# A change to a kernel

A Trainium2 kernel in raw Bass. Each change is traced through the code before it is run; then its result is given, and at the end why.

## The inputs

From the reference program:

~~~python
kernel_name = 'mk_adaln_d2_jaxref_r8_0104d7'
~~~

The reference program's inputs, by name, type and shape:

~~~text
L0_attn_x: float32 [8, 512, 128]
L0_attn_Wqkv: float32 [128, 384]
L0_attn_Wproj: float32 [128, 128]
L0_attn_bproj: float32 [128]
L0_attn_alpha: float32 [16]
L0_attn_beta: float32 [16]
L0_attn_gamma: float32 [16]
L0_attn_A: float32 [4, 16, 16]
L0_attn_Wphi1: float32 [4, 16, 8]
L0_attn_bphi1: float32 [4, 8]
L0_attn_Wphi2: float32 [4, 8, 2]
L0_attn_bphi2: float32 [4, 2]
L0_attn_Wpsi1: float32 [4, 16, 16]
L0_attn_bpsi1: float32 [4, 16]
L0_attn_ln_g: float32 [4, 16]
L0_attn_ln_b: float32 [4, 16]
L0_attn_Wpsi2: float32 [4, 16, 2]
L0_attn_bpsi2: float32 [4, 2]
L0_attn_mixing: float32 [4]
L0_attn_temp_scale: float32 []
L0_ffn_router_kernel_DE: float32 [128, 8]
L0_ffn_kernel_gating_EDF: float32 [8, 128, 256]
L0_ffn_kernel_up_EDF: float32 [8, 128, 256]
L0_ffn_kernel_down_EFD: float32 [8, 256, 128]
L0_c: float32 [8, 128]
L0_wmod: float32 [128, 768]
L1_attn_w_qkv: float32 [384, 128]
L1_attn_w_out: float32 [128, 128]
L1_attn_b_out: float32 [128]
L1_ffn_router_w: float32 [32, 128]
L1_ffn_router_bias: float32 [32]
L1_ffn_gate_w: float32 [32, 128, 128]
L1_ffn_up_w: float32 [32, 128, 128]
L1_ffn_down_w: float32 [32, 128, 128]
L1_ffn_sgate_w: float32 [512, 128]
L1_ffn_sup_w: float32 [512, 128]
L1_ffn_sdown_w: float32 [128, 512]
L1_c: float32 [8, 128]
L1_wmod: float32 [128, 768]
~~~

## The kernel

This version passes the check below. Parts that the changes do not touch are left out, as marked.

~~~python
from contextlib import ExitStack
import concourse.bass as bass
from concourse import mybir
F32 = mybir.dt.float32
F32R = mybir.dt.float32r
U32 = mybir.dt.uint32
ALU = mybir.AluOpType
ACT = mybir.ActivationFunctionType
AX = mybir.AxisListType
P = 128
NH = 16
HD = P // NH
HG = 4
NG = NH // HG
TOK = 512
NT = TOK // P
TEMPERATURE = 0.72
EPS = 1e-5
EXPERTS = [8, 32]
PER_EXPERT = [2, 1]
SHARED = [0, 4]
TOPK = [2, 4]
CHUNKS = [EXPERTS[l] * PER_EXPERT[l] + SHARED[l] for l in range(2)]
SHIFT_ROWS = 2
COPY0 = 8
M_SA, M_CA, M_GA, M_GAB, M_SB, M_CB, M_GB, M_PER = 0, 1, 2, 3, 4, 5, 6, 7
M_VAL = 14
M_COLS = 16
GT = NT * HG
NS = NG * GT
TLAG = GT + 6
PV_LAG = [2, 3]
P_TILES = 8
KZ_SLOTS = 3
Q_SLOT = [0, 1, 2, 0]
CHUNK_STEP = [4, 2]
CHUNK0 = 16
LAGS = [{"gate": 0, "silu": 1, "wide": 1, "weigh": 2, "up": 2, "hidden": 3, "down": 5},
        {"gate": 0, "silu": 1, "wide": 1, "weigh": 2, "up": 1, "hidden": 2, "down": 3}]
LAST_SLOT = 97
X_KINDS = ("mean1", "centre1", "var1", "rstd1", "norm1", "h_hi", "h_lo", "route_mm", "route1", "route2", "route3",
           "route4", "route5", "route_exp", "route_exp2", "w_tr", "w_hi", "w_lo", "gate", "silu", "wide", "weigh", "up", "hidden",
           "down", "result")
C_ID, C_ONES = 0, 128
C_LOQ, C_LOK, C_LOS, C_LOW, C_ONE2 = 256, 257, 258, 259, 260
C_HEAD = 264
C_RQ, C_RK = 280, 296
C_RT = 312
C_BM = 440
C_IOTA = 504
C_SEL = 536
C_COLS = 568
K_WQ, K_WK, K_P1, K_P2, K_A, K_PS1, K_PS2 = 0, 128, 256, 288, 296, 360, 424
K_BP1, K_BP2, K_BS1, K_G, K_B, K_BS2, K_MIX, K_TEMP, K_GAMMA = 432, 433, 434, 435, 436, 437, 438, 439, 440
K_BO = 441
K_C = 443
K_COLS = 459
A_Q, A_K, A_V, A_O, A_COLS = 0, 512, 1024, 1152, 1280
def kernel_body(nc, xT, attw, alpha, beta, modw, consts, kaw, ffg, ffu, ffd0, ffg1, ffu1, ffd1,
                                 router0, router1, rbias, outT):
    NB = xT.shape[0]
    ctx = ExitStack()
    with ctx:
        def sb(name, shape, dt=F32):
            return ctx.enter_context(nc.sbuf_tensor(name, shape, dt))
        def sem(name):
            return ctx.enter_context(nc.semaphore(name))
        x1T = nc.dram_tensor("x1T", [NB, P, TOK], F32, kind="Internal").ap()
        ps = ctx.enter_context(nc.psum_tensor("ps", [P, 8, TOK], F32))
        B_S = [[0, 1], [0]]
        B_ST, B_PV, B_MISC, B_ACC = 2, 4, 5, 7
        B_G, B_U = [6, 1], [6, 6]
        cst = sb("cst", [P, C_COLS])
        ident = cst[:, C_ID:C_ID + P]
        ones = cst[:, C_ONES:C_ONES + P]
        selr = sb("selr", [P, 32], F32R)
        aw = sb("aw", [P, A_COLS])
        bet = sb("bet", [P, NH])
        rw = [sb(f"rw{l}", [P, EXPERTS[l]]) for l in range(2)]
        rb = sb("rb", [P, EXPERTS[1]])
        MC = max(CHUNKS)
        whi = sb("whi", [P, 2, MC, P], F32R)
        wlo = sb("wlo", [P, 2, MC, P], F32R)
        wdn = sb("wdn", [P, MC, P])
# ... lines 85 to 92 left out
        kd = sb("kd", [P, 2, NB, NH])
        xn = sb("xn", [P, TOK])
        xa = sb("xa", [P, TOK])
        xe = sb("xe", [P, TOK])
        xc = sb("xc", [P, TOK])
        sq = sb("sq", [P, TOK])
        h = sb("h", [P, TOK])
        hhi = sb("hhi", [P, TOK], F32R)
        hlo = sb("hlo", [P, TOK], F32R)
        wst = sb("wst", [P, TOK], F32R)
        ebuf = sb("ebuf", [P, 4, TOK])
        sil, hid = ebuf[:, 0:2, :], ebuf[:, 2:4, :]
        h1 = ebuf[:, 3, :]
        pr = sb("pr", [P, P_TILES, TOK])
        stage = pr[:, :, :].rearrange("p a c -> p (a c)")
        alph = stage[:, 3 * TOK:4 * TOK]
# ... lines 109 to 126 left out
        r2 = sb("r2", [P, NT])
# ... lines 128 to 132 left out
        wd = sb("wd", [P, NT, P])
        c_in = sem("c_in")
        w_in = sem("w_in")
        g_in = sem("g_in")
# ... lines 137 to 139 left out
        pdve = sem("pdve")
# ... lines 141 to 152 left out
        N_CONST = 9
# ... lines 154 to 156 left out
        D_HM, D_KD, D_QK, D_AX, D_PS, D_SQ, D_LNG, D_TERM, D_ALL = (
            PRE["hm"], PRE["kd"], PRE["qk"], PRE["ax"], PRE["psi"], PRE["sq"], PRE["lng"], PRE["term"], PRE["all"])
        def sems(l):
            names = ("xn_in xa_in x_out mbnr mbar mbxr mom0 cent0 sqd0 logv0 rstd0 norm0 hr0 "
                     "mom1 cent1 sqd1 logv1 rstd1 norm1 hr1 stk_mm stk_t stk_r kzr s_mm s_red "
                     "sh_b sh_c sh_mm sh_t sh_r sh_q st_mm p_r pv o_c o_tr o_rc o_n a_tr a_ev proj xa1 xa2 "
                     "hhir hlor rt_mm rt_d rt_e w_c w_tr w_t w_r wb g_mm u_mm sil_r a_r t_r h_r dn xf").split()
            if l == 1:
                names += ["sq_p", "y_p", "ln_p", "e_r", "l_r"]
            return {n: sem(f"{n}{l}") for n in names}
        S = [sems(0), sems(1)]
        wsp = sem("wsp")
        wspd = sem("wspd")
        wstg = [sem(f"wstg{n}") for n in range(4)]
        ffw = [(ffg, ffu, ffd0), (ffg1, ffu1, ffd1)]
        PIECE = 4
        def pieces(l):
            return [(m, c0, min(PIECE, CHUNKS[l] - c0)) for m in range(2) for c0 in range(0, CHUNKS[l], PIECE)]
        def split_count(l, n):
            return l * len(pieces(0)) + n
        def staged(n):
            return ebuf[:, n % 4, :]
        srcx = [xT, x1T]
        dstx = [x1T, outT]
        STK = [("k", 0), ("q", 0), ("v", 0)] + [(w, t) for t in range(1, NG) for w in "kq"]
        STK_K = [STK.index(("k", t)) for t in range(NG)]
        STK_Q = [STK.index(("q", t)) for t in range(NG)]
        SPLITS = [n for n, (w, _) in enumerate(STK) if w != "v"]
        def at(b, per, k):
            reg, off = b
            return off * per + k if reg is None else reg * per + (off * per + k)
        def index(b):
            reg, off = b
            return off if reg is None else reg + off
        def is_batch(b, k):
            return b[0] is None and b[1] == k
        def wait(eng, semaphore, value):
            if not isinstance(value, int) or value > 0:
                eng.wait_ge(semaphore, value)
        def slots(l, attention, experts, following, weights):
            EC, NCH, STEP = EXPERTS[l] * PER_EXPERT[l], CHUNKS[l], CHUNK_STEP[l]
            for g in range(LAST_SLOT + 1):
                chunk = {kind: (g - CHUNK0 - lag) // STEP for kind, lag in LAGS[l].items()
                         if experts and g >= CHUNK0 + lag and (g - CHUNK0 - lag) % STEP == 0
                         and (g - CHUNK0 - lag) // STEP < NCH}
                u = g - TLAG
                if attention:
                    for t in range(NG):
                        if t >= 1 and g == GT * t - 9:
                            yield "k_hi", t
                        if t >= 1 and g == GT * t - 7:
                            yield "q_hi", t
                        if g == GT * t + 19:
# ... lines 210 to 212 left out
                    if g == 95:
                        yield "a_copy", 0
                if following and g in (87, 89):
                    yield "k_hi" if g == 87 else "q_hi", 0
                if experts and g == 17:
                    yield "w_hi", 0
                if "silu" in chunk:
                    yield "silu", chunk["silu"]
                if attention:
                    if l == 1 and 1 <= u <= NS:
                        yield "cubic", u - 1
                    if g < NS:
                        yield "score", g
                    if 0 <= u < NS:
                        yield "turned", u
                    if l == 1 and u >= 3 and u % 2 and (u - 3) // 2 < NS // 2:
                        yield "recip", (u - 3) // 2
                if weights and g >= 3 and (g - 3) % 4 == 0 and (g - 3) // 4 < len(pieces(l)):
                    yield "split", (g - 3) // 4
                if "weigh" in chunk and chunk["weigh"] < EC:
                    yield "weigh", chunk["weigh"]
                if "hidden" in chunk:
                    yield "hidden", chunk["hidden"]
                v = u - 5 - l
                if attention and v >= 0 and v % 4 == 0 and v // 4 < NG * NT:
                    yield "pv", v // 4
# ... lines 239 to 256 left out
                        yield "k_lo" if g == 87 else "q_lo", 0
                    if g == 93:
                        yield "v_copy", 0
                if experts:
                    for slot, kind in ((1, "centre1"), (5, "rstd1"), (6, "norm1"), (7, "h_hi"), (8, "h_lo"),
                                       (11, "route1"), (12, "route_exp"), (12, "route2"), (13, "route3"),
                                       (14, "route4"), (15, "route_exp2"), (15, "route5"), (17, "w_lo"),
                                       (CHUNK0 + STEP * (NCH - 1) + LAGS[l]["down"] + 2, "result")):
                        if g == slot:
                            yield kind, 0
                if attention and g == 97:
                    yield "add", 0
                if attention:
                    for t in range(NG):
                        if t >= 1 and g == GT * t - 10:
                            yield "k_mm", t
                        if t >= 1 and g == GT * t - 8:
                            yield "q_mm", t
                        if g == GT * t + 18:
# ... lines 276 to 284 left out
                        if g == slot:
                            yield kind, 0
                if experts:
                    for slot, kind in ((0, "mean1"), (4, "var1"), (10, "route_mm"), (16, "w_tr")):
                        if g == slot:
                            yield kind, 0
                if "wide" in chunk and chunk["wide"] < EC:
                    yield "wide", chunk["wide"]
                for kind in ("down", "gate", "up"):
                    if kind in chunk:
                        yield kind, chunk[kind]
        N_KINDS = ("mean0", "centre0", "var0", "rstd0", "norm0")
        def phases(eng, emit, before):
            def phase(l, attention, experts, following, weights=False):
                for kind, n in slots(l, attention, experts, following, weights):
                    first = n == 0 and kind in ("k_mm", "k_hi", "k_lo", "q_mm", "q_hi", "q_lo", "v_mm", "v_copy")
                    if first or kind in N_KINDS:
                        ln, b = following
                    elif kind in X_KINDS:
                        ln, b = l, experts
                    else:
                        ln, b = l, attention
                    emit(ln, kind, n, b)
            phase(0, None, None, (0, (None, 0)))
            for l in range(2):
                phase(l, (None, 0), None, (l, (None, 1)), True)
                before(l, (None, 1))
                with eng.Fori(1, NB - 1) as i:
                    before(l, (i, 0))
                    phase(l, (i, 0), (i, -1), (l, (i, 1)))
                before(l, (None, NB - 1))
                phase(l, (None, NB - 1), (None, NB - 2), None)
                phase(l, None, (None, NB - 1), (1, (None, 0)) if l == 0 else None)
        @block.sync
        def _(sp):
            sp.dma_start(cst[:, :], consts).then_inc(c_in, 16)
            sp.dma_start(kw, kaw).then_inc(c_in, 16)
            for l in range(2):
                sp.dma_start(stage[:, l * 768:(l + 1) * 768], modw[l]).then_inc(c_in, 16)
            sp.dma_start(aw[:, :], attw[0]).then_inc(c_in, 16)
            sp.dma_start(alph, alpha.partition_broadcast(P)).then_inc(c_in, 16)
            sp.dma_start(bet[:, :], beta.partition_broadcast(P)).then_inc(c_in, 16)
            sp.dma_start(rw[0][:, :], router0).then_inc(c_in, 16)
            sp.dma_start(rw[1][:, :], router1).then_inc(c_in, 16)
            sp.dma_start(rb[:, :], rbias.partition_broadcast(P)).then_inc(w_in, 16)
            sp.dma_start(xn[:, :], xT[0, :, :]).then_inc(px_in, 16)
            with sp.Fori(1, NB) as i:
                sp.wait_ge(lcent, i)
                sp.dma_start(xn[:, :], xT[i, :, :]).then_inc(px_in, 16)
            sp.wait_ge(lcent, NB)
            def load_next(l, b):
                wait(sp, S[l]["cent0"], at(b, 1, 0))
                if l == 1:
                    sp.wait_ge(S[0]["x_out"], at(b, 16, 16))
                    sp.wait_ge(S[0]["cent0"], NB)
                sp.dma_start(xn[:, :], srcx[l][index(b), :, :]).then_inc(S[l]["xn_in"], 16)
            def load_attention(l, b):
                wait(sp, S[l]["xa1"], at(b, 1, 0))
                if l == 1:
                    sp.wait_ge(S[0]["x_out"], at(b, 16, 16))
                    sp.wait_ge(S[0]["xa1"], NB)
                sp.dma_start(xa[:, :], srcx[l][index(b), :, :]).then_inc(S[l]["xa_in"], 16)
            def store(l, b):
                sp.wait_ge(S[l]["xf"], at(b, 1, 1))
                sp.dma_start(dstx[l][index(b), :, :], xe[:, :]).then_inc(S[l]["x_out"], 16)
            load_next(0, (None, 0))
            for l in range(2):
                s = S[l]
                if l == 0:
                    sp.wait_ge(pdve, D_ALL)
                load_attention(l, (None, 0))
                load_next(l, (None, 1))
                if l == 1:
                    sp.wait_ge(S[0]["dn"], NB * CHUNKS[0])
                    sp.wait_ge(S[0]["h_r"], NB * CHUNKS[0])
                for n, (m, c0, k) in enumerate(pieces(l)):
                    if n >= 4:
                        sp.wait_ge(wsp, split_count(l, n - 3))
                        sp.wait_ge(wspd, split_count(l, n - 3))
                    sp.dma_start(staged(n), ffw[l][m][:, c0 * P:(c0 + k) * P]).then_inc(wstg[n % 4], 16)
                    if n == 3:
                        sp.dma_start(wdn[:, 0:CHUNKS[l], :].rearrange("p a b -> p (a b)"), ffw[l][2]).then_inc(g_in, 16)
                with sp.Fori(1, NB - 1) as i:
                    load_attention(l, (i, 0))
                    load_next(l, (i, 1))
                    store(l, (i, -1))
                load_attention(l, (None, NB - 1))
                store(l, (None, NB - 2))
                if l == 0:
                    sp.wait_ge(s["proj"], NB)
                    sp.dma_start(aw[:, :], attw[1]).then_inc(w_in, 16)
                    load_next(1, (None, 0))
                store(l, (None, NB - 1))
                sp.wait_ge(s["x_out"], NB * 16)
        @block.gpsimd
        def _(pool):
            s0 = nc.gpsimd.memset(kz[:, :, :, :].bitcast(F32).rearrange("p a b c -> p (a b c)"), 0.0)
            s0.then_inc(zero_p, 1)
            nc.gpsimd.memset(vx[:, :, :, :], 0.0).then_inc(zero_p, 1)
            pool.wait_ge(zero_p, 2)
            nc.gpsimd.memset(vx[:, :, :, HD:HD + 1], 1.0).then_inc(ones_set, 1)
            nc.gpsimd.memset(shc[:, :, :], 0.0).then_inc(ones_set, 1)
            nc.gpsimd.memset(wd[:, :, :], 0.0).then_inc(ones_set, 1)
            def emit(l, kind, n, b):
                s = S[l]
                if kind == "k_lo":
                    wait(pool, s["sh_q"], at(b, 4, max(n - 1, 0)))
                    pool.wait_ge(s["stk_r"], at(b, 9, STK_K[n] + 1))
                    wait(pool, s["st_mm"], at(b, NS, GT if n == KZ_SLOTS else 0))
                    pool.nop(nofuse=True)
                    for j in range(HG):
                        q = slice(32 * j, 32 * j + 32)
                        nc.gpsimd.tensor_copy(kz[q, n % KZ_SLOTS, j, :], kst[q, n % 2, :]).then_inc(s["kzr"], 1)
                elif kind == "shift_lo":
                    pool.wait_ge(s["kzr"], at(b, 16, 4 * min(n + 2, NG)))
                    pool.wait_ge(s["sh_r"], at(b, 4, n + 1))
                    q = Q_SLOT[n]
                    nc.gpsimd.tensor_tensor(qst[:, q, :], qst[:, q, :].bitcast(F32), shr[:, :].bitcast(F32),
                                            ALU.add).then_inc(s["sh_q"], 1)
            phases(pool, emit, lambda l, b: None)
        @block.tensor
        def _(pe):
            mm = nc.tensor.matmul
            pe.wait_ge(c_in, 16 * N_CONST)
            pe.wait_ge(pact, ACT_SILU)
            for l in range(2):
# ... lines 411 to 414 left out
            def moments(i):
                pe.wait_ge(px_in, i * 16 + 16)
                wait(pe, lcent, i)
                mm(ps[:, 6, :], ones, xn[:, :], start=True, stop=True).then_inc(lmean, 1)
                pe.wait_ge(lsq, i + 1)
                wait(pe, llog, i)
                mm(ps[:, 7, :], ones, sq[:, :], start=True, stop=True).then_inc(lvar, 1)
            moments(0)
            with pe.Fori(1, NB) as i:
                moments(i)
            pe.wait_ge(pdve, D_HM)
            mm(ps[:, 1, 0:NB], kw[:, K_WQ:K_WQ + P], hsum[:, :], start=True, stop=True)
            mm(ps[:, 1, NB:2 * NB], kw[:, K_WK:K_WK + P], hsum[:, :], start=True, stop=True).then_inc(ppe, 1)
            pe.wait_ge(pdve, D_KD)
            for n, c in enumerate((C_RQ, C_RK)):
                last = mm(ps[0:16, 2, 0:P], cst[:, c:c + 16], kd[:, n, :, :].rearrange("p a b -> p (a b)"),
                          start=(n == 0), stop=(n == 1))
            last.then_inc(ppe, 1)
            pe.wait_ge(pdve, D_QK)
            mm(ps[0:32, 3, 0:P], kw[0:16, K_P1:K_P1 + 32], kt[0:16, 0, :], start=True, stop=True).then_inc(ppe, 1)
            mm(ps[0:64, 4, 0:P], kw[0:16, K_A:K_A + 64], kt[0:16, 0, :], start=True, stop=True).then_inc(ppe, 1)
            pe.wait_ge(pdve, D_AX)
            mm(ps[0:64, 5, 0:P], kw[0:64, K_PS1:K_PS1 + 64], kt[0:64, 1, :], start=True, stop=True).then_inc(ppe, 1)
# ... lines 438 to 449 left out
            def take(semaphore, value):
                wait(pe, *misc)
                misc[:] = [semaphore, value]
            def emit(l, kind, n, b):
                s = S[l]
                E, NCH = EXPERTS[l], CHUNKS[l]
                EC = E * PER_EXPERT[l]
# ... lines 457 to 527 left out
                elif kind == "proj":
                    take(s["xa1"], at(b, 1, 1))
                    mm(m, aw[:, A_O:A_O + P], o[:, :], start=True, stop=True).then_inc(s["proj"], 1)
                elif kind == "route_mm":
                    pe.wait_ge(s["hr1"], at(b, 1, 1))
                    take(s["rt_d"], at(b, RT_N[l], 1))
                    for q in range(NT):
                        last = mm(m[:, q * E:(q + 1) * E], h1[:, q * P:(q + 1) * P], rw[l][:, :],
                                  start=True, stop=True)
                    last.then_inc(s["rt_mm"], 1)
                elif kind == "w_tr":
                    pe.wait_ge(s["w_c"], at(b, 1, 1))
                    take(s["w_r"], at(b, 1, 1))
                    for q in range(NT):
                        last = nc.tensor.transpose(m[:, q * P:(q + 1) * P], wd[:, q, :], ident)
                    last.then_inc(s["w_tr"], 1)
                elif kind == "wide":
                    if n == 0:
                        pe.wait_ge(s["w_r"], at(b, 1, 1))
                    take(s["t_r"], at(b, EC, n + 1))
                    e = n // PER_EXPERT[l]
                    mm(m, selr[:, e:e + 1].to_broadcast([P, P]), wst[:, :], start=True, stop=True)\
                        .then_inc(s["wb"], 1)
                elif kind in ("gate", "up"):
                    g = kind == "gate"
                    if g and n == 0:
                        pe.wait_ge(s["hhir"], at(b, 1, 1))
                        pe.wait_ge(s["hlor"], at(b, 1, 1))
                    if l == 0 and not g:
                        pe.wait_ge(s["a_r"], at(b, NCH, n + 1))
                    elif n >= 1:
                        pe.wait_ge(s["a_r" if l == 1 and g else "h_r"], at(b, NCH, n))
                    bank = ps[:, B_G[l] if g else B_U[l], :]
                    w = 0 if g else 1
                    mm(bank, wlo[:, w, n, :], hhi[:, :], start=True, stop=False)
                    mm(bank, whi[:, w, n, :], hlo[:, :], start=False, stop=False)
                    mm(bank, whi[:, w, n, :], hhi[:, :], start=False, stop=True).then_inc(s["g_mm" if g else "u_mm"], 1)
                elif kind == "down":
                    pe.wait_ge(s["h_r"], at(b, NCH, n + 1))
                    mm(ps[:, B_ACC, :], wdn[:, n, :], hid[:, n % 2, :], start=(n == 0), stop=(n == NCH - 1))\
                        .then_inc(s["dn"], 1)
            def before(l, b):
                misc[:] = [S[l]["xa1"], at(b, 1, 0)]
                if is_batch(b, 1):
                    pe.wait_ge(wsp, split_count(l, len(pieces(l))))
                    pe.wait_ge(wspd, split_count(l, len(pieces(l))))
                    pe.wait_ge(g_in, 16 * (l + 1))
            pe.wait_ge(pdve, D_ALL)
            phases(pe, emit, before)
        @block.scalar
        def _(act):
# ... lines 579 to 606 left out
            def emit(l, kind, n, b):
                s = S[l]
                E, NCH = EXPERTS[l], CHUNKS[l]
# ... lines 610 to 647 left out
                elif kind == "sums":
# ... lines 649 to 651 left out
                    else:
                        wait(act, s["proj"], at(b, 1, 0))
                    nc.scalar.activation(o[:, :], ps[:, B_PV, :], ACT.Copy).then_inc(s["o_c"], 1)
                elif kind == "a_copy":
                    act.wait_ge(s["a_tr"], at(b, 1, 1))
# ... lines 657 to 660 left out
                    else:
                        nc.scalar.activation(o[:, :], m, ACT.Copy).then_inc(s["a_ev"], 1)
                elif kind == "split":
                    w, c0, k = pieces(l)[n]
                    act.wait_ge(wstg[n % 4], 16 * (split_count(l, n) // 4) + 16)
                    nc.scalar.activation(whi[:, w, c0:c0 + k, :].rearrange("p a b -> p (a b)"), staged(n),
                                         ACT.Copy).then_inc(wsp, 1)
                elif kind == "h_hi":
                    act.wait_ge(s["norm1"], at(b, 1, 1))
                    act.wait_ge(s["mbxr"], at(b, 1, 1))
                    o0 = l * M_PER + M_SB
                    nc.scalar.activation(hhi[:, :], xc[:, :], ACT.Identity, scale=mbx[:, o0 + 1:o0 + 2],
                                         bias=mbx[:, o0:o0 + 1]).then_inc(s["hhir"], 1)
                elif kind == "route_exp" or (kind == "route_exp2" and l == 0):
                    act.wait_ge(s["rt_d"], at(b, RT_N[l], RT_EXP if kind == "route_exp" else RT_EXP2))
                    nc.scalar.activation(ex[:, :, 0:E], lg[:, :, 0:E], ACT.Exp).then_inc(s["rt_e"], 1)
                elif kind == "w_hi":
                    act.wait_ge(s["w_tr"], at(b, 1, 1))
                    nc.scalar.activation(wst[:, :], m, ACT.Copy, scale=cst[:, C_LOW:C_LOW + 1]).then_inc(s["w_t"], 1)
                elif kind == "gate":
                    act.wait_ge(s["g_mm"], at(b, NCH, n + 1))
                    if n >= 2:
                        act.wait_ge(s["h_r"], at(b, NCH, n - 1))
                    v = sil[:, n % 2, :]
                    if l == 0:
                        nc.scalar.activation(v, ps[:, B_G[l], :], ACT.Tanh, scale=0.5).then_inc(s["sil_r"], 1)
                    else:
                        nc.scalar.activation(v, ps[:, B_G[l], :], ACT.Exp, scale=-1.0).then_inc(s["e_r"], 1)
                        act.wait_ge(s["e_r"], at(b, NCH, n + 1))
                        nc.scalar.activation(v, v, ACT.Ln, bias=1.0).then_inc(s["l_r"], 1)
                        act.wait_ge(s["l_r"], at(b, NCH, n + 1))
                        nc.scalar.activation(v, v, ACT.Exp, scale=-1.0).then_inc(s["sil_r"], 1)
            act.wait_ge(pdve, D_ALL)
            phases(act, emit, lambda l, b: None)
        @block.vector
        def _(dve):
            ve = nc.vector
            count = [0]
            def link(ins, name=None):
                count[0] += 1
                ins.then_inc(pdve, 1)
                dve.wait_ge(pdve, count[0])
                if name:
                    assert PRE[name] == count[0], (name, count[0])
            dve.wait_ge(c_in, 16 * N_CONST)
            link(ve.tensor_copy(selr[:, :], cst[:, C_SEL:C_SEL + 32]))
            link(ve.scalar_tensor_tensor(out=aw[:, A_Q:A_Q + 512], in0=aw[:, A_Q:A_Q + 512],
                                         scalar=float(HD) ** -0.5 / TEMPERATURE, in1=alph,
                                         op0=ALU.mult, op1=ALU.mult))
            dve.wait_ge(pact, ACT_ABS)
            for l in range(2):
                mp = ps[:, 0, l * 6 * NB:(l + 1) * 6 * NB].rearrange("p (a b) -> p b a", a=6)
# ... lines 713 to 723 left out
            def normed(i):
                dve.wait_ge(lmean, i + 1)
                wait(dve, lh, 2 * i)
                ve.tensor_tensor(xc[:, :], xn[:, :], ps[:, 6, :], ALU.subtract).then_inc(lcent, 1)
                ve.tensor_copy(mba[:, 0:M_VAL], modb[:, bass.ds(i, 1), 0:M_VAL].rearrange("p a b -> p (a b)")).then_inc(lh, 1)
                dve.wait_ge(lcent, i + 1)
                dve.wait_ge(lrs, i + 1)
                ve.tensor_tensor(xc[:, :], xc[:, :], sq[:, :], ALU.mult).then_inc(lnorm, 1)
                dve.wait_ge(lnorm, i + 1)
                dve.wait_ge(lh, 2 * i + 1)
# ... lines 734 to 741 left out
            link(ve.tensor_scalar(hsum[:, :], hsum[:, :], 1.0 / TOK, None, ALU.mult), "hm")
# ... lines 743 to 749 left out
            link(ve.tensor_copy(kt[0:16, 0, :], ps[0:16, 2, 0:P]), "qk")
            dve.wait_ge(ppe, PE_AX)
            link(ve.tensor_copy(kt[0:64, 1, :], ps[0:64, 4, 0:P]), "ax")
            dve.wait_ge(ppe, PE_PS)
            link(ve.tensor_scalar(kt[0:64, 2, :], ps[0:64, 5, 0:P], kw[0:64, K_BS1:K_BS1 + 1], None, ALU.add), "psi")
            dve.wait_ge(ppe, PE_MU)
            link(ve.tensor_tensor(kt[0:64, 3, :], kt[0:64, 2, :], ps[0:64, 4, 0:P], ALU.subtract))
            link(ve.tensor_tensor(kt[0:64, 4, :], kt[0:64, 3, :], kt[0:64, 3, :], ALU.mult), "sq")
# ... lines 758 to 775 left out
            def rt(s, l, b, step, ins):
                ins.then_inc(s["rt_d"], 1)
                dve.wait_ge(s["rt_d"], at(b, RT_N[l], step))
            def emit(l, kind, n, b):
                s = S[l]
                E, NCH = EXPERTS[l], CHUNKS[l]
                EC = E * PER_EXPERT[l]
                m = ps[:, B_MISC, :]
                def bc(t):
                    return t.unsqueeze(2).to_broadcast([P, NT, E])
                le, ee, re, me = lg[:, :, 0:E], ex[:, :, 0:E], rsc[:, :, 0:E], msk[:, :, 0:E]
                K = TOPK[l]
# ... lines 788 to 816 left out
                    ve.tensor_tensor(hlo[:, :], h1, hhi[:, :].bitcast(F32), ALU.subtract).then_inc(s["hlor"], 1)
# ... lines 818 to 928 left out
                elif kind == "route5":
                    if l == 0:
                        dve.wait_ge(s["rt_e"], at(b, 2, 2))
                        rt(s, l, b, 13, ve.tensor_tensor(re, ee, me, ALU.mult))
                    rt(s, l, b, 14 - l, ve.tensor_reduce(r1[:, :], re, AX.X, ALU.add))
                    if l == 0:
                        rt(s, l, b, 15, ve.tensor_scalar(r1[:, :], r1[:, :], 2.0, None, ALU.mult))
                    else:
                        rt(s, l, b, 14, ve.tensor_scalar(r1[:, :], r1[:, :], 1e-12, None, ALU.max))
                    rt(s, l, b, RT_N[l], ve.reciprocal(r2[:, :], r1[:, :]))
                    for r in range(2):
                        last = ve.tensor_tensor(wd[:, :, 32 * r:32 * r + E], re, bc(r2[:, :]), ALU.mult)
                    last.then_inc(s["w_c"], 1)
                elif kind == "w_lo":
                    dve.wait_ge(s["w_t"], at(b, 1, 1))
                    ve.tensor_tensor(wst[:, :], m, wst[:, :].bitcast(F32), ALU.subtract).then_inc(s["w_r"], 1)
                elif kind == "silu":
                    dve.wait_ge(s["sil_r"], at(b, NCH, n + 1))
                    v = sil[:, n % 2, :]
                    if l == 0:
                        ve.scalar_tensor_tensor(out=v, in0=v, scalar=1.0, in1=ps[:, B_G[l], :], op0=ALU.add,
                                                op1=ALU.mult).then_inc(s["a_r"], 1)
                    else:
                        ve.tensor_tensor(v, v, ps[:, B_G[l], :], ALU.mult).then_inc(s["a_r"], 1)
                elif kind == "weigh":
                    v = sil[:, n % 2, :]
                    dve.wait_ge(s["a_r"], at(b, NCH, n + 1))
                    dve.wait_ge(s["wb"], at(b, EC, n + 1))
                    ve.tensor_tensor(v, v, m, ALU.mult).then_inc(s["t_r"], 1)
                elif kind == "hidden":
                    v = sil[:, n % 2, :]
                    if n < EC:
                        dve.wait_ge(s["t_r"], at(b, EC, n + 1))
                    else:
                        dve.wait_ge(s["a_r"], at(b, NCH, n + 1))
                    dve.wait_ge(s["u_mm"], at(b, NCH, n + 1))
                    if n >= 2:
                        dve.wait_ge(s["dn"], at(b, NCH, n - 1))
                    ve.tensor_tensor(hid[:, n % 2, :], v, ps[:, B_U[l], :], ALU.mult).then_inc(s["h_r"], 1)
                elif kind == "result":
                    dve.wait_ge(s["dn"], at(b, NCH, NCH))
                    g0 = l * M_PER + M_GB
                    ve.scalar_tensor_tensor(out=xe[:, :], in0=ps[:, B_ACC, :], scalar=mbx[:, g0:g0 + 1],
                                            in1=xe[:, :], op0=ALU.mult, op1=ALU.add).then_inc(s["xf"], 1)
            phases(dve, emit, lambda l, b: None)
RT_N = [16, 15]
RT_EXP = 3
RT_EXP2 = 12
PRE = {"hm": 25, "kd": 27, "qk": 28, "ax": 29, "psi": 30, "sq": 32, "lng": 34, "term": 37, "all": 40}
def layouts(np, d):
    z = {}
    x = d["L0_attn_x"]
    z["xT"] = x.transpose(0, 2, 1)
    def stack(w):
        s = np.zeros((P, NG, HG, 32), np.float32)
        v = w.reshape(P, NG, HG, HD)
        for r in range(3):
            s[:, :, :, COPY0 + HD * r:COPY0 + HD * (r + 1)] = v
        return s.reshape(P, 512)
# ... lines 988 to 1020 left out
    T = 4
# ... lines 1022 to 1053 left out
def kernel(**inputs):
# ... lines 1055 to 1061 left out
    for name, v in z.items():
        v = _np.ascontiguousarray(v)
        arrays[f"in_{name}"] = v
        args[name] = nc.dram_tensor(f"in_{name}", v.shape, _mybir.dt.from_np(v.dtype), kind="ExternalInput").ap()
    out = nc.dram_tensor("out_T", z["xT"].shape, _mybir.dt.float32, kind="ExternalOutput").ap()
# ... lines 1067 to 1070 left out
~~~

## The check

Each version is built for the chip and then run in the instruction-level simulator with its race detector on. The run must end, and the outputs must be finite and agree with the reference within bounds. A version can fail by a data race, a semaphore race, a deadlock, NaN or inf, wrong values, a read of memory that it has not written, or a refusal by the build. The simulator fills memory that was never written with NaN and refuses most reads of bytes that still belong to an earlier tile.

## Change 1, to the kernel above

~~~diff
--- before.py
+++ after.py
@@ -34,12 +34,12 @@
 KZ_SLOTS = 3
 Q_SLOT = [0, 1, 2, 0]
 CHUNK_STEP = [4, 2]
-CHUNK0 = 16
-LAGS = [{"gate": 0, "silu": 1, "wide": 1, "weigh": 2, "up": 2, "hidden": 3, "down": 5},
-        {"gate": 0, "silu": 1, "wide": 1, "weigh": 2, "up": 1, "hidden": 2, "down": 3}]
+CHUNK0 = 18
+LAGS = [{"spread": 0, "gate": 0, "silu": 1, "weigh": 1, "up": 2, "hidden": 3, "down": 5},
+        {"spread": 0, "gate": 0, "silu": 1, "weigh": 1, "up": 2, "hidden": 3, "down": 4}]
 LAST_SLOT = 97
 X_KINDS = ("mean1", "centre1", "var1", "rstd1", "norm1", "h_hi", "h_lo", "route_mm", "route1", "route2", "route3",
-           "route4", "route5", "route_exp", "route_exp2", "w_tr", "w_hi", "w_lo", "gate", "silu", "wide", "weigh", "up", "hidden",
+           "route4", "route5", "route_exp", "route_exp2", "w_tr", "w_hi", "spread", "gate", "silu", "weigh", "up", "hidden",
            "down", "result")
 C_ID, C_ONES = 0, 128
 C_LOQ, C_LOK, C_LOS, C_LOW, C_ONE2 = 256, 257, 258, 259, 260
@@ -65,6 +65,7 @@
             return ctx.enter_context(nc.sbuf_tensor(name, shape, dt))
         def sem(name):
             return ctx.enter_context(nc.semaphore(name))
+        w_rows = nc.dram_tensor("w_rows", [2, NB, max(EXPERTS), TOK], F32, kind="Internal").ap()
         x1T = nc.dram_tensor("x1T", [NB, P, TOK], F32, kind="Internal").ap()
         ps = ctx.enter_context(nc.psum_tensor("ps", [P, 8, TOK], F32))
         B_S = [[0, 1], [0]]
@@ -73,7 +74,6 @@
         cst = sb("cst", [P, C_COLS])
         ident = cst[:, C_ID:C_ID + P]
         ones = cst[:, C_ONES:C_ONES + P]
-        selr = sb("selr", [P, 32], F32R)
         aw = sb("aw", [P, A_COLS])
         bet = sb("bet", [P, NH])
         rw = [sb(f"rw{l}", [P, EXPERTS[l]]) for l in range(2)]
@@ -99,7 +99,8 @@
         h = sb("h", [P, TOK])
         hhi = sb("hhi", [P, TOK], F32R)
         hlo = sb("hlo", [P, TOK], F32R)
-        wst = sb("wst", [P, TOK], F32R)
+        wt = sb("wt", [32, TOK])
+        wbr = sb("wbr", [P, 2, TOK])
         ebuf = sb("ebuf", [P, 4, TOK])
         sil, hid = ebuf[:, 0:2, :], ebuf[:, 2:4, :]
         h1 = ebuf[:, 3, :]
@@ -160,13 +161,14 @@
             names = ("xn_in xa_in x_out mbnr mbar mbxr mom0 cent0 sqd0 logv0 rstd0 norm0 hr0 "
                      "mom1 cent1 sqd1 logv1 rstd1 norm1 hr1 stk_mm stk_t stk_r kzr s_mm s_red "
                      "sh_b sh_c sh_mm sh_t sh_r sh_q st_mm p_r pv o_c o_tr o_rc o_n a_tr a_ev proj xa1 xa2 "
-                     "hhir hlor rt_mm rt_d rt_e w_c w_tr w_t w_r wb g_mm u_mm sil_r a_r t_r h_r dn xf").split()
+                     "hhir hlor rt_mm rt_d rt_e w_c w_tr w_r w_out g_mm u_mm sil_r a_r t_r h_r dn xf").split()
             if l == 1:
                 names += ["sq_p", "y_p", "ln_p", "e_r", "l_r"]
             return {n: sem(f"{n}{l}") for n in names}
         S = [sems(0), sems(1)]
         wsp = sem("wsp")
         wspd = sem("wspd")
+        wb_in = [sem(f"wb_in{n}") for n in range(2)]
         wstg = [sem(f"wstg{n}") for n in range(4)]
         ffw = [(ffg, ffu, ffd0), (ffg1, ffu1, ffd1)]
         PIECE = 4
@@ -200,6 +202,10 @@
                          if experts and g >= CHUNK0 + lag and (g - CHUNK0 - lag) % STEP == 0
                          and (g - CHUNK0 - lag) // STEP < NCH}
                 u = g - TLAG
+                if attention and g == 0:
+                    yield "load_attention", 0
+                if following and g == (40 if attention or experts else 0):
+                    yield "load_next", 0
                 if attention:
                     for t in range(NG):
                         if t >= 1 and g == GT * t - 9:
@@ -216,8 +222,6 @@
                     yield "k_hi" if g == 87 else "q_hi", 0
                 if experts and g == 17:
                     yield "w_hi", 0
-                if "silu" in chunk:
-                    yield "silu", chunk["silu"]
                 if attention:
                     if l == 1 and 1 <= u <= NS:
                         yield "cubic", u - 1
@@ -229,6 +233,8 @@
                         yield "recip", (u - 3) // 2
                 if weights and g >= 3 and (g - 3) % 4 == 0 and (g - 3) // 4 < len(pieces(l)):
                     yield "split", (g - 3) // 4
+                if "silu" in chunk:
+                    yield "silu", chunk["silu"]
                 if "weigh" in chunk and chunk["weigh"] < EC:
                     yield "weigh", chunk["weigh"]
                 if "hidden" in chunk:
@@ -260,12 +266,17 @@
                 if experts:
                     for slot, kind in ((1, "centre1"), (5, "rstd1"), (6, "norm1"), (7, "h_hi"), (8, "h_lo"),
                                        (11, "route1"), (12, "route_exp"), (12, "route2"), (13, "route3"),
-                                       (14, "route4"), (15, "route_exp2"), (15, "route5"), (17, "w_lo"),
+                                       (14, "route4"), (15, "route_exp2"), (15, "route5"),
                                        (CHUNK0 + STEP * (NCH - 1) + LAGS[l]["down"] + 2, "result")):
                         if g == slot:
                             yield kind, 0
                 if attention and g == 97:
                     yield "add", 0
+                if "spread" in chunk and chunk["spread"] < EC and chunk["spread"] % PER_EXPERT[l] == 0:
+                    yield "spread", chunk["spread"] // PER_EXPERT[l]
+                for kind in ("down", "gate", "up"):
+                    if kind in chunk:
+                        yield kind, chunk[kind]
                 if attention:
                     for t in range(NG):
                         if t >= 1 and g == GT * t - 10:
@@ -288,12 +299,7 @@
                     for slot, kind in ((0, "mean1"), (4, "var1"), (10, "route_mm"), (16, "w_tr")):
                         if g == slot:
                             yield kind, 0
-                if "wide" in chunk and chunk["wide"] < EC:
-                    yield "wide", chunk["wide"]
-                for kind in ("down", "gate", "up"):
-                    if kind in chunk:
-                        yield kind, chunk[kind]
-        N_KINDS = ("mean0", "centre0", "var0", "rstd0", "norm0")
+        N_KINDS = ("load_next", "mean0", "centre0", "var0", "rstd0", "norm0")
         def phases(eng, emit, before):
             def phase(l, attention, experts, following, weights=False):
                 for kind, n in slots(l, attention, experts, following, weights):
@@ -332,6 +338,14 @@
                 sp.wait_ge(lcent, i)
                 sp.dma_start(xn[:, :], xT[i, :, :]).then_inc(px_in, 16)
             sp.wait_ge(lcent, NB)
+            def route(l, b):
+                sp.wait_ge(S[l]["w_r"], at(b, 1, 1))
+                sp.dma_start(w_rows[l, index(b), 0:EXPERTS[l], :], wt[0:EXPERTS[l], :]).then_inc(S[l]["w_out"], 16)
+                sp.wait_ge(S[l]["w_out"], at(b, 16, 16))
+            def spread(l, b, e):
+                if e >= 2:
+                    sp.wait_ge(S[l]["t_r"], at(b, EXPERTS[l] * PER_EXPERT[l], (e - 1) * PER_EXPERT[l]))
+                sp.dma_start(wbr[:, e % 2, :], w_rows[l, index(b), e, :].partition_broadcast(P))                    .then_inc(wb_in[e % 2], 16)
             def load_next(l, b):
                 wait(sp, S[l]["cent0"], at(b, 1, 0))
                 if l == 1:
@@ -347,35 +361,36 @@
             def store(l, b):
                 sp.wait_ge(S[l]["xf"], at(b, 1, 1))
                 sp.dma_start(dstx[l][index(b), :, :], xe[:, :]).then_inc(S[l]["x_out"], 16)
-            load_next(0, (None, 0))
-            for l in range(2):
-                s = S[l]
-                if l == 0:
-                    sp.wait_ge(pdve, D_ALL)
-                load_attention(l, (None, 0))
-                load_next(l, (None, 1))
-                if l == 1:
-                    sp.wait_ge(S[0]["dn"], NB * CHUNKS[0])
-                    sp.wait_ge(S[0]["h_r"], NB * CHUNKS[0])
-                for n, (m, c0, k) in enumerate(pieces(l)):
+            def emit(l, kind, n, b):
+                if kind == "load_next":
+                    load_next(l, b)
+                elif kind == "load_attention":
+                    if l == 0 and is_batch(b, 0):
+                        sp.wait_ge(pdve, D_ALL)
+                    load_attention(l, b)
+                elif kind == "w_hi":
+                    route(l, b)
+                elif kind == "spread":
+                    spread(l, b, n)
+                elif kind == "result":
+                    store(l, b)
+                elif kind == "split":
+                    if n == 0:
+                        if l == 1:
+                            sp.wait_ge(S[0]["dn"], NB * CHUNKS[0])
+                            sp.wait_ge(S[0]["h_r"], NB * CHUNKS[0])
+                        sp.dma_start(wdn[:, 0:CHUNKS[l], :].rearrange("p a b -> p (a b)"), ffw[l][2])                            .then_inc(g_in, 16)
+                    w, c0, k = pieces(l)[n]
                     if n >= 4:
                         sp.wait_ge(wsp, split_count(l, n - 3))
                         sp.wait_ge(wspd, split_count(l, n - 3))
-                    sp.dma_start(staged(n), ffw[l][m][:, c0 * P:(c0 + k) * P]).then_inc(wstg[n % 4], 16)
-                    if n == 3:
-                        sp.dma_start(wdn[:, 0:CHUNKS[l], :].rearrange("p a b -> p (a b)"), ffw[l][2]).then_inc(g_in, 16)
-                with sp.Fori(1, NB - 1) as i:
-                    load_attention(l, (i, 0))
-                    load_next(l, (i, 1))
-                    store(l, (i, -1))
-                load_attention(l, (None, NB - 1))
-                store(l, (None, NB - 2))
-                if l == 0:
-                    sp.wait_ge(s["proj"], NB)
+                    sp.dma_start(staged(n), ffw[l][w][:, c0 * P:(c0 + k) * P]).then_inc(wstg[n % 4], 16)
+                elif kind == "add" and l == 0 and is_batch(b, NB - 1):
+                    sp.wait_ge(S[0]["proj"], NB)
                     sp.dma_start(aw[:, :], attw[1]).then_inc(w_in, 16)
-                    load_next(1, (None, 0))
-                store(l, (None, NB - 1))
-                sp.wait_ge(s["x_out"], NB * 16)
+            phases(sp, emit, lambda l, b: None)
+            for l in range(2):
+                sp.wait_ge(S[l]["x_out"], NB * 16)
         @block.gpsimd
         def _(pool):
             s0 = nc.gpsimd.memset(kz[:, :, :, :].bitcast(F32).rearrange("p a b c -> p (a b c)"), 0.0)
@@ -385,23 +400,43 @@
             nc.gpsimd.memset(vx[:, :, :, HD:HD + 1], 1.0).then_inc(ones_set, 1)
             nc.gpsimd.memset(shc[:, :, :], 0.0).then_inc(ones_set, 1)
             nc.gpsimd.memset(wd[:, :, :], 0.0).then_inc(ones_set, 1)
+            full = [None, 0]
+            quad = [None, 0]
+            def after(last):
+                if last[0] is not None:
+                    pool.wait_ge(*last)
+                    last[0] = None
             def emit(l, kind, n, b):
                 s = S[l]
                 if kind == "k_lo":
-                    wait(pool, s["sh_q"], at(b, 4, max(n - 1, 0)))
+                    after(full)
                     pool.wait_ge(s["stk_r"], at(b, 9, STK_K[n] + 1))
                     wait(pool, s["st_mm"], at(b, NS, GT if n == KZ_SLOTS else 0))
                     pool.nop(nofuse=True)
                     for j in range(HG):
                         q = slice(32 * j, 32 * j + 32)
                         nc.gpsimd.tensor_copy(kz[q, n % KZ_SLOTS, j, :], kst[q, n % 2, :]).then_inc(s["kzr"], 1)
+                    quad[:] = [s["kzr"], at(b, 16, 4 * n + 4)]
                 elif kind == "shift_lo":
-                    pool.wait_ge(s["kzr"], at(b, 16, 4 * min(n + 2, NG)))
+                    after(quad)
                     pool.wait_ge(s["sh_r"], at(b, 4, n + 1))
                     q = Q_SLOT[n]
                     nc.gpsimd.tensor_tensor(qst[:, q, :], qst[:, q, :].bitcast(F32), shr[:, :].bitcast(F32),
                                             ALU.add).then_inc(s["sh_q"], 1)
-            phases(pool, emit, lambda l, b: None)
+                    full[:] = [s["sh_q"], at(b, 4, n + 1)]
+                elif kind == "weigh":
+                    EC = EXPERTS[l] * PER_EXPERT[l]
+                    after(quad)
+                    pool.wait_ge(s["a_r"], at(b, CHUNKS[l], n + 1))
+                    e = n // PER_EXPERT[l]
+                    pool.wait_ge(wb_in[e % 2], at(b, 8 * EXPERTS[l], 8 * NB * EXPERTS[0] * l + 16 * (e // 2) + 16))
+                    v = sil[:, n % 2, :]
+                    nc.gpsimd.tensor_tensor(v, v, wbr[:, e % 2, :], ALU.mult).then_inc(s["t_r"], 1)
+                    full[:] = [s["t_r"], at(b, EC, n + 1)]
+            def before(l, b):
+                full[0] = None
+                quad[:] = [S[l]["kzr"], at(b, 16, 4)]
+            phases(pool, emit, before)
         @block.tensor
         def _(pe):
             mm = nc.tensor.matmul
@@ -541,13 +576,6 @@
                     for q in range(NT):
                         last = nc.tensor.transpose(m[:, q * P:(q + 1) * P], wd[:, q, :], ident)
                     last.then_inc(s["w_tr"], 1)
-                elif kind == "wide":
-                    if n == 0:
-                        pe.wait_ge(s["w_r"], at(b, 1, 1))
-                    take(s["t_r"], at(b, EC, n + 1))
-                    e = n // PER_EXPERT[l]
-                    mm(m, selr[:, e:e + 1].to_broadcast([P, P]), wst[:, :], start=True, stop=True)\
-                        .then_inc(s["wb"], 1)
                 elif kind in ("gate", "up"):
                     g = kind == "gate"
                     if g and n == 0:
@@ -676,7 +704,7 @@
                     nc.scalar.activation(ex[:, :, 0:E], lg[:, :, 0:E], ACT.Exp).then_inc(s["rt_e"], 1)
                 elif kind == "w_hi":
                     act.wait_ge(s["w_tr"], at(b, 1, 1))
-                    nc.scalar.activation(wst[:, :], m, ACT.Copy, scale=cst[:, C_LOW:C_LOW + 1]).then_inc(s["w_t"], 1)
+                    nc.scalar.activation(wt[:, :], m[0:32, :], ACT.Copy).then_inc(s["w_r"], 1)
                 elif kind == "gate":
                     act.wait_ge(s["g_mm"], at(b, NCH, n + 1))
                     if n >= 2:
@@ -703,7 +731,6 @@
                 if name:
                     assert PRE[name] == count[0], (name, count[0])
             dve.wait_ge(c_in, 16 * N_CONST)
-            link(ve.tensor_copy(selr[:, :], cst[:, C_SEL:C_SEL + 32]))
             link(ve.scalar_tensor_tensor(out=aw[:, A_Q:A_Q + 512], in0=aw[:, A_Q:A_Q + 512],
                                          scalar=float(HD) ** -0.5 / TEMPERATURE, in1=alph,
                                          op0=ALU.mult, op1=ALU.mult))
@@ -936,12 +963,7 @@
                     else:
                         rt(s, l, b, 14, ve.tensor_scalar(r1[:, :], r1[:, :], 1e-12, None, ALU.max))
                     rt(s, l, b, RT_N[l], ve.reciprocal(r2[:, :], r1[:, :]))
-                    for r in range(2):
-                        last = ve.tensor_tensor(wd[:, :, 32 * r:32 * r + E], re, bc(r2[:, :]), ALU.mult)
-                    last.then_inc(s["w_c"], 1)
-                elif kind == "w_lo":
-                    dve.wait_ge(s["w_t"], at(b, 1, 1))
-                    ve.tensor_tensor(wst[:, :], m, wst[:, :].bitcast(F32), ALU.subtract).then_inc(s["w_r"], 1)
+                    ve.tensor_tensor(wd[:, :, 0:E], re, bc(r2[:, :]), ALU.mult).then_inc(s["w_c"], 1)
                 elif kind == "silu":
                     dve.wait_ge(s["sil_r"], at(b, NCH, n + 1))
                     v = sil[:, n % 2, :]
@@ -950,11 +972,6 @@
                                                 op1=ALU.mult).then_inc(s["a_r"], 1)
                     else:
                         ve.tensor_tensor(v, v, ps[:, B_G[l], :], ALU.mult).then_inc(s["a_r"], 1)
-                elif kind == "weigh":
-                    v = sil[:, n % 2, :]
-                    dve.wait_ge(s["a_r"], at(b, NCH, n + 1))
-                    dve.wait_ge(s["wb"], at(b, EC, n + 1))
-                    ve.tensor_tensor(v, v, m, ALU.mult).then_inc(s["t_r"], 1)
                 elif kind == "hidden":
                     v = sil[:, n % 2, :]
                     if n < EC:
@@ -974,7 +991,7 @@
 RT_N = [16, 15]
 RT_EXP = 3
 RT_EXP2 = 12
-PRE = {"hm": 25, "kd": 27, "qk": 28, "ax": 29, "psi": 30, "sq": 32, "lng": 34, "term": 37, "all": 40}
+PRE = {"hm": 24, "kd": 26, "qk": 27, "ax": 28, "psi": 29, "sq": 31, "lng": 33, "term": 36, "all": 39}
 def layouts(np, d):
     z = {}
     x = d["L0_attn_x"]
~~~

### Trace

1. Hunks in order.
 - Constants: CHUNK0 16→18, new LAGS, kind "wide" becomes "spread", "w_lo" dropped.
 - DRAM `w_rows` [2, NB, 32, 512] is added; `selr` and `wst` go; `wt` [32,512] and `wbr` [P,2,512] come.
 - Semaphores: `w_t` and `wb` are dropped per layer, `w_out` is added per layer, and two `wb_in` are added.
 - `slots`: load_attention, load_next and spread are yielded; silu moves after the attention items; down/gate/up move before the attention matmuls.
 - Sync: now walks `phases`, with route and spread.
 - Pool: takes weigh, with `full`/`quad` waits.
 - PE: wide is removed. ACT: w_hi writes `wt`. DVE: one `wd` write, no weigh, one link fewer, PRE lowered by one.

2. PRE. The removed link stood before "hm", so every printed entry drops by one: 25→24, 40→39. The assertion `PRE[name] == count[0]` agrees. Semaphore total: -4 +2 +2 = 0.

3. Space. Removed 128 + 2048 B, added 2048 + 4096 B: net +3968 B per partition. Allocations at lines 85 to 92 and 109 to 126 are left out, so the total cannot be formed.

4. Legality. Pool's `tensor_tensor(v, v, wbr[...])` has SBUF operands only. ACT reads `m[0:32, :]` from PSUM and writes fp32 SBUF. The DMAs are fp32 to fp32, between DRAM and SBUF. The source may repeat in a broadcast.

5. Are all 32 rows of `wt` defined? PE transposes the whole `wd[:, q, :]` for q=0..3, giving bank 5 all 512 columns. `wd` is memset to 0 by Pool, and DVE writes columns 0:E. Route copies rows 0:8 or 0:32. Row e holds expert e's weight, so `wbr` carries the value formerly built by the selector matmul.

6. Misc bank 5. `w_tr` does `take(s["w_r"], at(b,1,1))`; w_r is now raised by the ACT read of `m`. The next user therefore waits for the sole reader. Removing wide takes away its producer and reader together. `before` restores the xa1 token, which proj leaves.

7. Is `wt` overwritten while its DMA reads it? Sync waits w_out 16(b+1), then issues spreads; these raise wb_in, Pool weighs, t_r rises, and DVE hidden waits t_r. DVE's later w_c leads to w_tr and ACT's next w_hi. Closed. The same sync wait orders the DRAM rows before spread reads them, as the Trainium skill's DMA page requires (completion semaphore, not the same queue).

8. `wbr` slots. Spread e≥2 waits t_r (e-1)*PER. Layer 0, e=2: t_r≥2, chunks 0 and 1 done, expert 0 finished. e=7: t_r≥12, experts 0..5 done. Layer 1, e=31: t_r≥30, experts 0..29 done. Spreads 0 and 1 have no t_r wait; does the last batch's reader remain? Route waited w_r, which follows w_c, which follows DVE's hidden on every t_r of the last batch. Closed.

9. wb_in counts. Each parity receives E/2 DMAs per batch: 16*4=64 in layer 0, 256 in layer 1. The wait uses per=8E, offset 16*(e//2)+16 and a layer-1 base of 8*NB*8 = 64*NB. Layer 0 expert 3: parity 1, value 32, its second DMA. Two DMAs on one parity are never in flight together: for e≥2 the t_r wait follows a weigh that waited for the earlier one, and for spreads 0 and 1 route's w_r wait follows DVE's hidden on every t_r of the last batch. No partial-count ambiguity.

10. Chunk order, layer 1 (step 2). Gate n is at slot 18+2n; silu and weigh at 19+2n; up at 20+2n; hidden at 21+2n; down at 22+2n.
 - Gate n waits a_r n: silu n-1 at 17+2n. ACT waits h_r n-1: hidden n-2 at 17+2n.
 - Up n waits h_r n: hidden n-1 at 19+2n. Hidden n waits dn n-1: down n-2 at 18+2n.
 - All are earlier. Last down is at 92, result at 94.

11. Layer 0 (step 4). Gate n at 18+4n waits hidden n-1 at 17+4n. Up at 20+4n waits silu at 19+4n, so shared bank 6 alternates safely. Down 15 is at 83, result at 85. Spread e at 18+8e precedes its weigh one slot later. w_tr is at 16 and w_hi at 17, so spread 0 at 18 follows.

12. Can sync block the others? Its waits all name earlier items or its own: route waits w_r of the same item, store waits xf, and split n waits wsp/wspd n-3 (four slots a piece). load_attention at 0 waits the previous xa1. load_next at 40 waits the previous cent0; the mean0 slot is left out, and sync has no printed wait on the following batch's mean0. Layer 1's first split waits S[0] dn and h_r NB*16, complete after the drain phase. The last "add" waits proj NB, which does not depend on that load.

13. Store of the result at 85 or 94 precedes "add" at 97 and the next batch. A Fori body keeps offset -1 for experts, as before. Both layers' x_out are waited at the end.

14. Weights. `wdn` is now loaded at split 0, not after piece 3. Layer 0: D_ALL was already waited by load_attention at slot 0. Layer 1: the dn wait precedes it. PE still waits g_in 16(l+1).

15. Pool ordering. Does dropping k_lo's sh_q wait expose data? k_lo reads `kst` and writes `kz`; shift_lo uses `qst` and `shr`: disjoint. The GPSIMD page warns that consecutive Pool instructions are no barrier between cores, but weigh reads nothing another Pool instruction wrote. `after(full)` and `after(quad)` order the kinds. At a body's start quad = kzr 16b+4, reached by k_lo 0 in the previous phase's slot 89 or so; the last weigh (79 or 81) is before that k_lo. Register-based tokens are reset by `before` on leaving the loop.

16. `sil` sharing. ACT writes, then DVE after sil_r, Pool after a_r, DVE hidden after t_r; ACT reuse waits h_r. For n≥EC hidden waits a_r. Closed.

17. Left open: result moves from 91 to 94 in layer 1 and from 83 to 85 in layer 0 and reads `mbx`; the line refilling `mbx` is left out, as are hidden aliases and other `emit` branches. No printed line places a refill there.

18. Weighing. No printed line gives a race, a cycle or a wrong count. The riskiest new access is the unguarded write of `wbr` by spreads 0 and 1, closed by route's `sp.wait_ge(S[l]["w_r"], ...)` together with hidden's t_r wait. Residual risk is SBUF space and the unseen slots. The forecast is a pass.

Verdict before the run: it passes the check (chance of passing: 77 in 100).

### Result

The version passed the check.

## Why change 1 passed

A near version produced NaN or inf:

~~~text
NonfiniteError: w_rows has 65536 nan elements, 100%
~~~

From that version to this one:

~~~diff
--- before.py
+++ after.py
@@ -35,5 +35,5 @@
 Q_SLOT = [0, 1, 2, 0]
 CHUNK_STEP = [4, 2]
-CHUNK0 = 16
+CHUNK0 = 18
 LAGS = [{"spread": 0, "gate": 0, "silu": 1, "weigh": 1, "up": 2, "hidden": 3, "down": 5},
         {"spread": 0, "gate": 0, "silu": 1, "weigh": 1, "up": 2, "hidden": 3, "down": 4}]
~~~

The riskiest place is the DRAM round trip of the routing weights. On sync, `spread` reads `w_rows[l, index(b), e, :]`, and only `route`, emitted at kind `w_hi`, writes it. Spreads 0 and 1 have no `t_r` wait, so nothing in `spread` holds expert 0 behind `route`. The order comes from sync's own program. `if experts and g == 17` yields `w_hi`, and `CHUNK0 = 18` puts the first spread one slot later. `route` ends with `sp.wait_ge(S[l]["w_out"], at(b, 16, 16))`, so the rows have landed before that spread is issued.

The near version differs only in `CHUNK0 = 16`. Its spread 0 falls in slot 16, one slot before `route`, and reads a row never written. The message fits: the broadcast read of one row is 128 * 512 = 65536 elements, 100% NaN. The whole tensor would hold 2 * 8 * 32 * 512 = 262144 elements, with NB = 8 from `kd`'s 128 columns over NH = 16. Spread 1, at 24 or 18, comes after slot 17, so likely only expert 0's row is at fault.

The deciding rule comes from the code and from the DMA skill page: a DMA that reads what an earlier DMA wrote must be issued after a wait on that DMA's completion semaphore.

On a chip. No chip run of this version is shown, and a pass in the simulator leaves that open.

The trace in hindsight. The forecast was right. Step 11 decided it: "w_tr is at 16 and w_hi at 17, so spread 0 at 18 follows", together with step 7 on the `w_out` wait. Step 18 names another access, the overwrite of `wbr`, as riskiest.

Step 15 is false in one number: "k_lo 0 in the previous phase's slot 89 or so". The code has `"k_lo" if g == 87`, so the slot is 87; it still follows the last weigh at 79 or 81.

Steps 3 and 17 left SBUF space and the `mbx` refill open; steps 12 and 17 touch left-out slots. The pass settles for this check that space sufficed and no fault arose there.

To carry over. When data is handed through DRAM by two DMAs placed from a slot table, compute the slot of the first reader and of the writer with its completion wait, since a change of one start constant can put the read first.
